# A change to a kernel

A Trainium2 kernel in raw Bass. Each change is traced through the code before it is run; then its result is given, and at the end why.

## The inputs

From the reference program:

~~~python
kernel_name = 'mk_seq_postln_d1_jaxref_r4_90f13b'
_drawn_inputs = setup_inputs
def setup_inputs(seed: int=0):
    np.random.seed(seed)
    _w = jnp.asarray
    def _L0_attn_setup():
        import jax, jax.numpy as jnp
        import numpy as np
        B, L, D = (8, 1024, 256)
        K = 32
        key = jax.random.key(seed)
        kx, kw, kb = jax.random.split(key, 3)
        x = jax.random.normal(kx, (B, L, D), dtype=jnp.float32)
        W = jax.random.normal(kw, (K, D), dtype=jnp.float32) * 0.02
        b = jax.random.normal(kb, (K,), dtype=jnp.float32) * 0.02
        return {'x': x, 'W': W, 'b': b}
    _L0_attn_in = _L0_attn_setup()
    def _L0_ffn_setup():
        import jax, jax.numpy as jnp
        import numpy as np
        E, K = (8, 2)
        DM, DE = (256, 704)
        B, S = (1, 512)
        EPS = 1e-06
        def _rmsnorm(x, w):
            var = jnp.mean(jnp.square(x), axis=-1, keepdims=True)
            return x * jax.lax.rsqrt(var + EPS) * w
        key = jax.random.key(seed)
        kx, kg, k1, k2, k3 = jax.random.split(key, 5)
        def kaiming_uniform(k, shape, fan_in):
            bound = 1.0 / np.sqrt(fan_in)
            return jax.random.uniform(k, shape, jnp.float32, -bound, bound)
        return {'x': jax.random.normal(kx, (B, S, DM), jnp.float32), 'gate_w': kaiming_uniform(kg, (E, DM), DM), 'rms_w': jnp.ones((DM,), jnp.float32), 'W1': kaiming_uniform(k1, (E, DE, DM), DE * DM), 'W2': kaiming_uniform(k2, (E, DE, DM), DE * DM), 'W3': kaiming_uniform(k3, (E, DM, DE), DM * DE)}
    _L0_ffn_in = _L0_ffn_setup()
    _d = {'L0_attn_x': _L0_attn_in['x'], 'L0_attn_W': _L0_attn_in['W'], 'L0_attn_b': _L0_attn_in['b'], 'L0_ffn_gate_w': _L0_ffn_in['gate_w'], 'L0_ffn_rms_w': _L0_ffn_in['rms_w'], 'L0_ffn_W1': _L0_ffn_in['W1'], 'L0_ffn_W2': _L0_ffn_in['W2'], 'L0_ffn_W3': _L0_ffn_in['W3']}
    _x0 = _d['L0_attn_x']
    _d['L0_attn_x'] = jax.random.normal(jax.random.fold_in(jax.random.key(seed), 1), (4, 1024, 256), dtype=_x0.dtype)
    del _x0
    return _d
def setup_inputs(seed=0):
    import zlib
    import numpy as np
    out = dict(_drawn_inputs(seed))
    spreads = {'L0_ffn_rms_w': (1.0, 0.6)}
    factors = {'L0_attn_b': 8.0,
     'L0_ffn_gate_w': 64.0,
     'L0_ffn_W1': 64.0,
     'L0_ffn_W2': 64.0,
     'L0_ffn_W3': 64.0}
    for name, (base, spread) in spreads.items():
        noise = np.random.default_rng([zlib.crc32(name.encode()), seed]).standard_normal(out[name].shape)
        drawn = base * np.exp(spread * noise) if base else spread * noise
        out[name] = jnp.asarray(drawn.astype(out[name].dtype))
    for name, factor in factors.items():
        out[name] = (out[name] * factor).astype(out[name].dtype)
    return out
~~~

## The kernel

This version passes the check below.

~~~python
import concourse.bass as bass
from concourse import mybir
from contextlib import ExitStack
F32 = mybir.dt.float32
BF16 = mybir.dt.bfloat16
I32 = mybir.dt.int32
U32 = mybir.dt.uint32
ALU = mybir.AluOpType
ACT = mybir.ActivationFunctionType
AXX = mybir.AxisListType.X
P = 128
class Chain:
    def __init__(self, eng, sem):
        self.eng, self.sem, self.n, self.shift = eng, sem, 0, None
    def link(self, ins):
        ins.then_inc(self.sem, 1)
        self.n += 1
        self.eng.wait_ge(self.sem, self.n if self.shift is None else self.shift + self.n)
    def enter(self, i, per):
        self.start, self.per, self.shift = self.n, per, i * per
    def leave(self, rounds):
        assert self.n == self.start + self.per, (self.n - self.start, self.per)
        self.n, self.shift = self.start + self.per * rounds, None
def build(nc, x, x_t, band_w_t, band_b, gate_w_t, rms_w, w12, w3_main, w3_tail, out):
    B, L, D = x.shape
    KB = band_b.shape[1]
    E = gate_w_t.shape[1]
    TAIL = w3_tail.shape[1]
    N = B * L
    NT = N // P
    TB = L // P
    KC = D // P
    DE = w12.shape[2] // (2 * KC)
    TOPK = 2
    NC = TOPK * NT
    ST = NC + E - 1
    PAIRS = (ST - 3) // 2
    HALF = DE // 2
    FC = (DE + P - 1) // P
    FOFF = [f * P for f in range(FC - 1)] + [DE - P]
    BW = 160
    EW = 2 * KC * DE
    EW3 = FC * D
    LN_EPS, RMS_EPS = 1e-5, 1e-6
    RB = 8
    assert ST % 2 == 1 and E == 8 and B % 2 == 0 and TB % 4 == 0 and BW >= P + KB and TAIL == DE - (FC - 1) * P
    band_d = nc.dram_tensor("band_d", [NT, P * (BW + 1)], F32).ap()
    y_d = nc.dram_tensor("y_d", [N, D], F32).ap()
    moe_d = nc.dram_tensor("moe_d", [TOPK * N + P, D], F32).ap()
    x_rows = x.rearrange("b (j p) d -> b p j d", p=P)
    out_rows = out.rearrange("b (j p) d -> b p j d", p=P)
    moe_pairs = moe_d[0:TOPK * N, :].rearrange("(k t p) d -> t p k d", k=TOPK, p=P)
    with ExitStack() as ctx:
        def sb(name, shape, dt=F32):
            return ctx.enter_context(nc.sbuf_tensor(name, shape, dt))
        def sem(name):
            return ctx.enter_context(nc.semaphore(name))
        bank = [ctx.enter_context(nc.psum_tensor(f"bank{i}", [P, 512], F32)) for i in range(4)]
        up_ps = ctx.enter_context(nc.psum_tensor("up_ps", [P, 2, 512], F32))
        gate_ps = ctx.enter_context(nc.psum_tensor("gate_ps", [P, 2, 512], F32))
        w12_sb = sb("w12_sb", [P, E * EW])
        w3_sb = sb("w3_sb", [P, E * EW3])
        xt_sb = [w12_sb[:, (E - 2) * EW + p * KC * L:(E - 2) * EW + (p + 1) * KC * L]
                 .rearrange("p (c l) -> p c l", c=KC) for p in range(2)]
        assert 2 * KC * L <= 2 * EW
        tok = sb("tok", [P, B * (TB + 1), D])
        ident = sb("ident", [P, P])
        tri = sb("tri", [P, P], BF16)
        ones = sb("ones", [P, P], BF16)
        zero_b = sb("zero_b", [P, 2 * ST], BF16)
        zeros = sb("zeros", [P, BW + 1])
        iota_p = sb("iota_p", [P, P], BF16)
        iota_s = sb("iota_s", [P, ST], BF16)
        iota_e = sb("iota_e", [P, E])
        row_1 = sb("row_1", [P, 1])
        combo = sb("combo", [P, NC])
        band_wt = sb("band_wt", [P, KC, KB])
        gate_wt = sb("gate_wt", [P, KC, E])
        bias_sb = sb("bias_sb", [P, KB])
        rms_sb = sb("rms_sb", [P, D])
        stats = sb("stats", [P, NT, 6])
        mean = sb("mean", [P, NT])
        rstd = sb("rstd", [P, NT])
        var = sb("var", [P, NT])
        root = sb("root", [P, NT])
        tmp = sb("tmp", [P, NT])
        shift = sb("shift", [P, NT])
        ssq = sb("ssq", [P, NT])
        soft_s = sb("soft_s", [P, TB])
        rl_sb = sb("rl_sb", [P, TB, E])
        top_v = sb("top_v", [P, TB, 8])
        top_i = sb("top_i", [P, TB, 8], U32)
        val = sb("val", [P, NT, TOPK])
        idx_f = sb("idx_f", [P, NT, TOPK])
        mix_w = sb("mix_w", [P, TOPK, NT])
        seg = [sb(f"seg{q}", [P, E]) for q in range(2)]
        seg_n = sb("seg_n", [P, E])
        seg_i = sb("seg_i", [P, E], I32)
        pos_f = sb("pos_f", [P, NC])
        pos_i = sb("pos_i", [P, NC], I32)
        part_i = sb("part_i", [P, NC], I32)
        lo_f = sb("lo_f", [P, NC])
        hi_f = sb("hi_f", [P, NC])
        list_f = sb("list_f", [P, ST])
        list_z = sb("list_z", [P, ST])
        dst_i = sb("dst_i", [P, ST], I32)
        src_i = sb("src_i", [P, ST], I32)
        owner = sb("owner", [P, ST], I32)
        gat_i = [sb(f"gat_i{q}", [P, 1], I32) for q in range(2)]
        sca_i = [sb(f"sca_i{q}", [P, 1], I32) for q in range(2)]
        arena = sb("arena", [P, 3900])
        def carve(at, sizes):
            views = []
            for n, dt, pattern, dims in sizes:
                words = n if dt in (F32, I32) else n // 2
                v = arena[:, at:at + words]
                v = v if dt == F32 else v.bitcast(dt)
                views.append(v.rearrange(pattern, **dims) if pattern else v)
                at += words
            assert at <= 3900, at
            return views
        a = carve(0, [(D, F32, None, {})] * 4 + [(D, F32, "p (c n) -> p c n", dict(c=KC))] * 2
                  + [(TB * KB, F32, "p (j k) -> p j k", dict(k=KB))] * 2
                  + [(2 * P, F32, None, {})] * 6)
        y_sb, yt_sb, prob, band_sb, band_t = a[0:4], a[4:6], a[6:8], a[8:12], a[12:14]
        a = carve(6 * D, [(NC * E, F32, "p (k t e) -> p k t e", dict(k=TOPK, e=E))]
                  + [(NT * E, F32, "p (t e) -> p t e", dict(e=E))] * 2
                  + [(NT * E, BF16, "p (t e) -> p t e", dict(e=E))]
                  + [(P, BF16, None, {})] * RB + [(2 * ST, BF16, "p (a j) -> p a j", dict(a=2))] * RB)
        chosen, scan, picked, oh_lo, oh_hi = a[0], a[1:3], a[3], a[4:4 + RB], a[4 + RB:]
        own_cmp = carve(6 * D, [(ST * E, F32, "p (j e) -> p j e", dict(e=E))])[0]
        a = carve(0, [(D, F32, None, {})] * 2 + [(D, F32, "p (c n) -> p c n", dict(c=KC))] * 2
                  + [(D, F32, None, {})] * 2 + [(DE, F32, None, {})] * 2
                  + [(FC * P, F32, "p (f n) -> p f n", dict(n=P))])
        yg, ygt, o_sb, silu_sb, hid, hid_t = a[0:2], a[2:4], a[4:6], a[6], a[7], a[8]
        pair = carve(0, [(TOPK * D, F32, "p (k d) -> p k d", dict(k=TOPK))] * 4)
        square = carve(14 * D, [(D, F32, None, {})])[0]
        zero_ready = sem("zero_ready")
        const_ready = sem("const_ready")
        consts_in = sem("consts_in")
        band_zeroed = sem("band_zeroed")
        x_in = sem("x_in")
        xt_in = [sem(f"xt_in{q}") for q in range(2)]
        logits_ready = sem("logits_ready")
        logits_used = sem("logits_used")
        shifted = sem("shifted")
        exp_done = sem("exp_done")
        prob_ready = sem("prob_ready")
        skewed = [sem(f"skewed{q}") for q in range(2)]
        band_in = [sem(f"band_in{q}") for q in range(4)]
        bandt_ready = sem("bandt_ready")
        bandt_done = sem("bandt_done")
        mixed = sem("mixed")
        mix_used = sem("mix_used")
        dve_chain = sem("dve_chain")
        dve_tick = sem("dve_tick")
        var_ready = sem("var_ready")
        root_ready = sem("root_ready")
        z_ready = sem("z_ready")
        sq_done = sem("sq_done")
        y_ready = sem("y_ready")
        y_out = [sem(f"y_out{q}") for q in range(4)]
        yt_ready = sem("yt_ready")
        yt_done = sem("yt_done")
        routed = sem("routed")
        router_used = sem("router_used")
        gap_ready = sem("gap_ready")
        gap_exp = sem("gap_exp")
        picked_ready = sem("picked_ready")
        ranks_ready = sem("ranks_ready")
        onehot_ready = sem("onehot_ready")
        onehot_used = sem("onehot_used")
        list_ready = sem("list_ready")
        lists_done = sem("lists_done")
        w3_zeroed = sem("w3_zeroed")
        weights_in = sem("weights_in")
        table_warm = sem("table_warm")
        gat_copied = sem("gat_copied")
        dst_copied = sem("dst_copied")
        pool_tick = sem("pool_tick")
        gathered = [sem(f"gathered{q}") for q in range(2)]
        ygt_ready = sem("ygt_ready")
        ygt_done = sem("ygt_done")
        hid_ps_ready = sem("hid_ps_ready")
        silu_done = sem("silu_done")
        hid_done = sem("hid_done")
        hidt_ready = sem("hidt_ready")
        hidt_done_a = sem("hidt_done_a")
        hidt_done_b = sem("hidt_done_b")
        o_ps_ready = sem("o_ps_ready")
        o_done = sem("o_done")
        scattered = sem("scattered")
        pair_in = [sem(f"pair_in{q}") for q in range(4)]
        pair_used = sem("pair_used")
        var2_ready = sem("var2_ready")
        root2_ready = sem("root2_ready")
        shift_ready = sem("shift_ready")
        normed = sem("normed")
        res_out = sem("res_out")
        block = ctx.enter_context(nc.Block())
        @block.sync
        def _(sp):
            for q in range(4):
                sp.sem_inc(y_out[q], 16)
            sp.dma_start(band_wt[:], band_w_t.rearrange("(c p) k -> p c k", p=P)).then_inc(consts_in, 16)
            sp.dma_start(bias_sb[:], band_b.to_broadcast([P, KB])).then_inc(consts_in, 16)
            sp.dma_start(gate_wt[:], gate_w_t.rearrange("(c p) e -> p c e", p=P)).then_inc(consts_in, 16)
            sp.dma_start(rms_sb[:], rms_w.to_broadcast([P, D])).then_inc(consts_in, 16)
            for b in range(B):
                if b >= 2:
                    sp.wait_ge(logits_ready, b - 1)
                sp.dma_start(xt_sb[b % 2], x_t[:, b * L:(b + 1) * L].rearrange("(c p) l -> p c l", p=P)) \
                    .then_inc(xt_in[b % 2], 16)
                sp.dma_start(tok[:, b * (TB + 1):b * (TB + 1) + TB, :], x_rows[b]).then_inc(x_in, 16)
            def weights(e):
                sp.dma_start(w12_sb[:, e * EW:(e + 1) * EW], w12[e]).then_inc(weights_in, 16)
                sp.dma_start(w3_sb[:, e * EW3:(e + 1) * EW3 - D], w3_main[e]).then_inc(weights_in, 16)
                sp.dma_start(w3_sb[P - TAIL:P, (e + 1) * EW3 - D:(e + 1) * EW3], w3_tail[e]).then_inc(weights_in, 16)
            sp.wait_ge(w3_zeroed, 1)
            for q in range(2):
                sp.wait_ge(skewed[q], 16 + 16 * (B // 2))
            for q in range(4):
                sp.dma_start(band_sb[q][:, 0:BW], band_d[q:q + 1, 0:P * BW].rearrange("a (p c) -> p (a c)", p=P)) \
                    .then_inc(band_in[q], 16)
            with sp.Fori(1, NT // 4) as i:
                for q in range(4):
                    sp.wait_ge(bandt_ready, i * 4 + (q - 3))
                    sp.dma_start(band_sb[q][:, 0:BW],
                                 band_d[bass.ds(i * 4 + q, 1), 0:P * BW].rearrange("a (p c) -> p (a c)", p=P)) \
                        .then_inc(band_in[q], 16)
            for e in range(E):
                weights(e)
            with sp.Fori(0, NT // 4) as i:
                for q in range(4):
                    sp.wait_ge(y_ready, i * 4 + (q + 1))
                    sp.dma_start(y_d[bass.ds((i * 4 + q) * P, P), :], y_sb[q]).then_inc(y_out[q], 16)
            sp.wait_ge(scattered, 16 * ST)
            with sp.Fori(0, B) as b:
                for j in range(TB):
                    sp.wait_ge(pair_used, b * TB + (j + 1))
                    sp.dma_start(pair[j % 4], moe_pairs[bass.ds(b * TB + j, 1)].rearrange("a p k d -> p (a k) d")) \
                        .then_inc(pair_in[j % 4], 16)
            with sp.Fori(0, B) as b:
                sp.wait_ge(normed, b * TB + TB)
                sp.dma_start(out_rows[bass.ds(b, 1)].rearrange("a p j d -> p (a j) d"),
                             tok[:, bass.ds(b * (TB + 1), TB), :]).then_inc(res_out, 16)
            sp.wait_ge(res_out, 16 * B)
        @block.gpsimd
        def _(pool):
            pool.memset(zeros[:], 0.0).then_inc(zero_ready, 1)
            for t in (ident, tri, zero_b):
                pool.memset(t[:], 0.0).then_inc(zero_ready, 1)
            for b in range(B):
                pool.memset(tok[:, b * (TB + 1) + TB, :], 0.0).then_inc(zero_ready, 1)
            for q in range(4):
                pool.memset(band_sb[q][:, BW:2 * P], 0.0).then_inc(zero_ready, 1)
            pool.memset(w3_sb[0:P - TAIL, :].rearrange("p (e f d) -> p e f d", e=E, f=FC)[:, :, FC - 1, :], 0.0) \
                .then_inc(w3_zeroed, 1)
            pool.memset(ones[:], 1.0).then_inc(const_ready, 1)
            for t, step, base, down in ((iota_p, 1, 0, 0), (iota_s, 1, 0, 0), (iota_e, 1, 0, 0),
                                        (row_1, 1, 1, 1), (combo, 1, 0, 0)):
                pool.iota(t[:], pattern=[[step, t.shape[1]]], base=base, channel_multiplier=down,
                          allow_small_or_imprecise_dtypes=True).then_inc(const_ready, 1)
            pool.wait_ge(zero_ready, 4 + B + 4)
            pool.affine_select(out=ident[:], in_=ident[:], compare_op=ALU.not_equal, fill=1.0, base=0,
                               pattern=[[-1, P]], channel_multiplier=1).then_inc(const_ready, 1)
            pool.affine_select(out=tri[:], in_=tri[:], compare_op=ALU.is_ge, fill=1.0, base=0,
                               pattern=[[-1, P]], channel_multiplier=1).then_inc(const_ready, 1)
            def gather(n, q, first=False):
                if not first:
                    pool.wait_ge(ygt_ready, n - 1)
                pool.tensor_copy(gat_i[q][:], src_i[:, bass.ds(n, 1)]).then_inc(gat_copied, 1)
                pool.wait_ge(gat_copied, n + 1)
                pool.sem_inc(pool_tick, 1)
                pool.indirect_dma_start(out=yg[q], out_offset=None, in_=y_d[:, :],
                                        in_offset=bass.IndirectOffsetOnAxis(ap=gat_i[q][:], axis=0)) \
                    .then_inc(gathered[q], 16)
            def scatter(n, q, first=False):
                if not first:
                    pool.wait_ge(scattered, n * 16)
                pool.tensor_copy(sca_i[q][:], dst_i[:, bass.ds(n, 1)]).then_inc(dst_copied, 1)
                pool.wait_ge(dst_copied, n + 1)
                pool.wait_ge(o_done, n + 1)
                pool.sem_inc(pool_tick, 1)
                pool.indirect_dma_start(out=moe_d[:, :],
                                        out_offset=bass.IndirectOffsetOnAxis(ap=sca_i[q][:], axis=0),
                                        in_=o_sb[q], in_offset=None).then_inc(scattered, 16)
            for q in range(4):
                pool.wait_ge(y_out[q], 16 + 16 * (NT // 4))
            pool.wait_ge(lists_done, 1)
            gather(0, 0, first=True)
            gather(1, 1, first=True)
            gather(2, 0)
            scatter(0, 0, first=True)
            gather(3, 1)
            scatter(1, 1)
            gather(4, 0)
            scatter(2, 0)
            with pool.Fori(1, PAIRS) as i:
                gather(i * 2 + 3, 1)
                scatter(i * 2 + 1, 1)
                gather(i * 2 + 4, 0)
                scatter(i * 2 + 2, 0)
            scatter(ST - 2, 1)
            scatter(ST - 1, 0)
        @block.scalar
        def _(act):
            act.wait_ge(zero_ready, 1)
            act.dma_start(band_d.rearrange("t (p c) -> p t c", p=P),
                          zeros[:].rearrange("p (a c) -> p a c", a=1).to_broadcast([P, NT, BW + 1])) \
                .then_inc(band_zeroed, 16)
            for q in range(2):
                act.sem_inc(skewed[q], 16)
            act.activation(root[:, 0:1], zeros[:, 0:1], ACT.Exp).then_inc(table_warm, 1)
            act.wait_ge(band_zeroed, 16)
            with act.Fori(0, B // 2) as i:
                for q in range(2):
                    b = i * 2 + q
                    act.wait_ge(shifted, b + 1)
                    act.activation(prob[q], prob[q], ACT.Exp).then_inc(exp_done, 1)
                    act.wait_ge(prob_ready, b + 1)
                    act.dma_start(band_d[bass.ds(b * TB, TB), :].rearrange("j (p c) -> p j c", p=P)[:, :, 0:KB],
                                  prob[q]).then_inc(skewed[q], 16)
            with act.Fori(0, NT // 2) as i:
                for q in range(2):
                    act.wait_ge(bandt_ready, i * 2 + (q + 1))
                    act.activation(band_t[q], bank[q][:, 0:2 * P], ACT.Copy).then_inc(bandt_done, 1)
            act.wait_ge(var_ready, 1)
            act.activation(root[:], var[:], ACT.Sqrt).then_inc(root_ready, 1)
            with act.Fori(0, B) as b:
                for j in range(TB):
                    act.wait_ge(z_ready, b * TB + (j + 1))
                    act.activation(square, tok[:, bass.ds(b * (TB + 1) + j, 1), :].rearrange("p a d -> p (a d)"),
                                   ACT.Square, accum_out=ssq[:, bass.ds(b * TB + j, 1)]).then_inc(sq_done, 1)
                    act.wait_ge(sq_done, b * TB + (j + 1))
            act.wait_ge(var_ready, 2)
            act.activation(root[:], var[:], ACT.Sqrt).then_inc(root_ready, 1)
            with act.Fori(0, NT // 2) as i:
                for q in range(2):
                    act.wait_ge(yt_ready, i * 2 + (q + 1))
                    act.activation(yt_sb[q].rearrange("p c n -> p (c n)"), bank[q][:, 0:D], ACT.Copy) \
                        .then_inc(yt_done, 1)
            act.wait_ge(gap_ready, 1)
            act.activation(root[:], var[:], ACT.Exp).then_inc(gap_exp, 1)
            act.wait_ge(lists_done, 1)
            act.activation(root[:, 0:1], zeros[:, 0:1], ACT.Silu).then_inc(table_warm, 1)
            def ygt_copy(n, q):
                act.wait_ge(ygt_ready, n + 1)
                act.activation(ygt[q].rearrange("p c n -> p (c n)"), bank[0][:, 0:D], ACT.Copy).then_inc(ygt_done, 1)
            def silu(n):
                act.wait_ge(hid_ps_ready, n + 1)
                act.activation(silu_sb.rearrange("p (a n) -> p a n", a=2), up_ps[:, :, 0:HALF], ACT.Silu) \
                    .then_inc(silu_done, 1)
            def hidt_copy(n):
                act.wait_ge(hidt_ready, n + 1)
                act.activation(hid_t[:, 4:FC, :].rearrange("p f n -> p (f n)"), bank[2][:, 0:(FC - 4) * P], ACT.Copy) \
                    .then_inc(hidt_done_b, 1)
            def out_copy(n, q, first=False):
                act.wait_ge(o_ps_ready, n + 1)
                if not first:
                    act.wait_ge(scattered, n * 16 - 16)
                act.activation(o_sb[q], bank[3][:, 0:D], ACT.Copy).then_inc(o_done, 1)
            ygt_copy(0, 0)
            ygt_copy(1, 1)
            silu(0)
            hidt_copy(0)
            ygt_copy(2, 0)
            silu(1)
            out_copy(0, 0, first=True)
            def tile_pair(i, first=False):
                for u in range(2):
                    n = i * 2 + (1 + u)
                    hidt_copy(n)
                    ygt_copy(n + 2, 1 - u)
                    silu(n + 1)
                    out_copy(n, 1 - u, first=first and u == 0)
            tile_pair(0, first=True)
            with act.Fori(1, PAIRS) as i:
                tile_pair(i)
            hidt_copy(ST - 2)
            silu(ST - 1)
            out_copy(ST - 2, 1)
            hidt_copy(ST - 1)
            out_copy(ST - 1, 0)
            act.activation(root[:, 0:1], zeros[:, 0:1], ACT.Sqrt).then_inc(table_warm, 1)
            act.wait_ge(table_warm, 3)
            with act.Fori(0, B) as b:
                act.wait_ge(var2_ready, b + 1)
                act.activation(root[:, bass.ds(b * TB, TB)], var[:, bass.ds(b * TB, TB)], ACT.Sqrt) \
                    .then_inc(root2_ready, 1)
                act.wait_ge(shift_ready, b + 1)
                for j in range(TB):
                    row = tok[:, bass.ds(b * (TB + 1) + j, 1), :].rearrange("p a d -> p (a d)")
                    act.activation(row, row, ACT.Identity, scale=rstd[:, bass.ds(b * TB + j, 1)],
                                   bias=shift[:, bass.ds(b * TB + j, 1)]).then_inc(normed, 1)
        @block.vector
        def _(dve):
            chain = Chain(dve, dve_chain)
            link = chain.link
            def wide(ap, n):
                m = ap.shape[1]
                return ap.rearrange("p (m o) -> p m o", o=1).to_broadcast([P, m, n])
            def tile_of(b, j):
                return tok[:, bass.ds(b * (TB + 1) + j, 1), :].rearrange("p a d -> p (a d)")
            def col(t, at, n=1):
                return t[:, bass.ds(at, n)]
            def moments(at, n, eps):
                st = stats[:, bass.ds(at, n), :]
                even, odd = st[:, :, 1], st[:, :, 4]
                m, v, t = col(mean, at, n), col(var, at, n), col(tmp, at, n)
                link(dve.tensor_tensor(m, even, odd, ALU.add))
                dve.tensor_scalar(m, m, 0.5, None, ALU.mult)
                link(dve.tensor_tensor(t, even, odd, ALU.subtract))
                link(dve.scalar_tensor_tensor(out=t, in0=t, scalar=0.25, in1=t, op0=ALU.mult, op1=ALU.mult))
                link(dve.tensor_tensor(v, st[:, :, 2], st[:, :, 5], ALU.add))
                link(dve.scalar_tensor_tensor(out=v, in0=v, scalar=1.0 / D, in1=t, op0=ALU.mult, op1=ALU.add))
                return dve.tensor_scalar(v, v, eps, None, ALU.add)
            def inverse_root(at, n):
                r, v, t = col(rstd, at, n), col(var, at, n), col(tmp, at, n)
                link(dve.reciprocal(r, col(root, at, n)))
                link(dve.tensor_tensor(t, r, r, ALU.mult))
                link(dve.tensor_tensor(t, t, v, ALU.mult))
                link(dve.tensor_scalar(t, t, -0.5, 1.5, ALU.mult, ALU.add))
                link(dve.tensor_tensor(r, r, t, ALU.mult))
            dve.sem_inc(logits_used, 2)
            dve.sem_inc(mix_used, 2)
            dve.sem_inc(router_used, 1)
            dve.sem_inc(pair_used, 4)
            dve.wait_ge(consts_in, 64)
            with dve.Fori(0, B // 2) as i:
                chain.enter(i, 10)
                for q in range(2):
                    b = i * 2 + q
                    dve.wait_ge(logits_ready, b + 1)
                    dve.wait_ge(skewed[q], i * 16 + 16)
                    ins = dve.tensor_tensor(prob[q], bank[q][:, 0:TB * KB].rearrange("p (j k) -> p j k", k=KB),
                                            bias_sb[:].rearrange("p (o k) -> p o k", o=1).to_broadcast([P, TB, KB]),
                                            ALU.add)
                    link(ins)
                    link(dve.tensor_reduce(soft_s[:], prob[q], AXX, ALU.max))
                    dve.sem_inc(logits_used, 1)
                    dve.tensor_tensor(prob[q], prob[q], wide(soft_s[:], KB), ALU.subtract).then_inc(shifted, 1)
                    dve.wait_ge(exp_done, b + 1)
                    link(dve.tensor_reduce(soft_s[:], prob[q], AXX, ALU.add))
                    link(dve.reciprocal(soft_s[:], soft_s[:]))
                    link(dve.tensor_tensor(prob[q], prob[q], wide(soft_s[:], KB), ALU.mult))
                    dve.sem_inc(prob_ready, 1)
                chain.leave(B // 2)
            dve.wait_ge(x_in, 16 * B)
            with dve.Fori(0, B) as b:
                for j in range(TB):
                    t = b * TB + j
                    dve.wait_ge(mixed, t + 1)
                    dve.tensor_tensor(tile_of(b, j), tile_of(b, j), bank[2 + j % 2][:, 0:D], ALU.add) \
                        .then_inc(mix_used, 1)
                    dve.wait_ge(mix_used, t + 3)
                    dve.bn_stats(stats[:, bass.ds(t, 1), :].rearrange("p a s -> p (a s)"), tile_of(b, j)) \
                        .then_inc(dve_chain, 1)
            chain.n += NT
            dve.wait_ge(dve_chain, chain.n)
            moments(0, NT, LN_EPS).then_inc(var_ready, 1)
            dve.wait_ge(root_ready, 1)
            inverse_root(0, NT)
            with dve.Fori(0, B) as b:
                for j in range(TB):
                    t = b * TB + j
                    dve.tensor_scalar(tile_of(b, j), tile_of(b, j), col(mean, t), col(rstd, t),
                                      ALU.subtract, ALU.mult).then_inc(z_ready, 1)
            dve.wait_ge(z_ready, NT)
            dve.wait_ge(sq_done, NT)
            dve.tensor_scalar(var[:], ssq[:], 1.0 / D, RMS_EPS, ALU.mult, ALU.add).then_inc(var_ready, 1)
            dve.wait_ge(root_ready, 2)
            inverse_root(0, NT)
            with dve.Fori(0, B) as b:
                chain.enter(b, 3)
                for j in range(TB):
                    t = b * TB + j
                    dve.wait_ge(y_out[j % 4], b * (TB // 4 * 16) + (16 + 16 * (j // 4)))
                    dve.wait_ge(routed, t + 1)
                    dve.scalar_tensor_tensor(out=y_sb[j % 4], in0=tile_of(b, j), scalar=col(rstd, t), in1=rms_sb[:],
                                             op0=ALU.mult, op1=ALU.mult).then_inc(y_ready, 1)
                dve.wait_ge(routed, b * TB + (TB + 4))
                link(dve.tensor_copy(rl_sb[:], up_ps[:, 0, 0:TB * E].rearrange("p (j e) -> p j e", e=E)))
                dve.sem_inc(router_used, 1)
                for j in range(TB):
                    last = dve.max(top_v[:, j, :], rl_sb[:, j, :])
                link(last)
                dve.sem_inc(dve_tick, 1)
                for j in range(TB):
                    last = dve.max_index(top_i[:, j, :], top_v[:, j, :], rl_sb[:, j, :])
                link(last)
                dve.tensor_copy(val[:, bass.ds(b * TB, TB), :], top_v[:, :, 0:TOPK])
                dve.tensor_copy(idx_f[:, bass.ds(b * TB, TB), :], top_i[:, :, 0:TOPK])
            chain.leave(B)
            link(dve.tensor_copy(tmp[:], rstd[:]))
            dve.tensor_tensor(var[:], val[:, :, 1], val[:, :, 0], ALU.subtract).then_inc(gap_ready, 1)
            for k in range(TOPK):
                link(dve.tensor_tensor(chosen[:, k], wide(idx_f[:, :, k], E),
                                       iota_e[:].rearrange("p (o e) -> p o e", o=1).to_broadcast([P, NT, E]),
                                       ALU.is_equal))
            dve.tensor_tensor(picked, chosen[:, 0], chosen[:, 1], ALU.add).then_inc(picked_ready, 1)
            dve.wait_ge(gap_exp, 1)
            link(dve.tensor_scalar(tmp[:], root[:], 2.0, 2.0, ALU.mult, ALU.add))
            link(dve.reciprocal(mix_w[:, 0, :], tmp[:]))
            link(dve.tensor_tensor(mix_w[:, 1, :], root[:], mix_w[:, 0, :], ALU.mult))
            dve.wait_ge(ranks_ready, 1)
            ranks = gate_ps[:, 0, 0:NT * E].rearrange("p (t e) -> p t e", e=E)
            totals = gate_ps[:, 0, NT * E:2 * NT * E].rearrange("p (t e) -> p t e", e=E)
            link(dve.tensor_copy(scan[0], totals))
            now, step = 0, 1
            while step < NT:
                dve.tensor_copy(scan[1 - now][:, 0:step, :], scan[now][:, 0:step, :])
                link(dve.tensor_tensor(scan[1 - now][:, step:, :], scan[now][:, step:, :], scan[now][:, :NT - step, :],
                                       ALU.add))
                now, step = 1 - now, step * 2
            link(dve.tensor_scalar(seg_n[:], scan[now][:, NT - 1, :], float(P - 1), None, ALU.add))
            link(dve.tensor_copy(seg_i[:], seg_n[:]))
            link(dve.tensor_scalar(seg_i[:], seg_i[:], 7, None, ALU.arith_shift_right))
            link(dve.tensor_copy(seg_n[:], seg_i[:]))
            link(dve.tensor_copy(seg[0][:], seg_n[:]))
            cur, step = 0, 1
            while step < E:
                dve.tensor_copy(seg[1 - cur][:, 0:step], seg[cur][:, 0:step])
                link(dve.tensor_tensor(seg[1 - cur][:, step:], seg[cur][:, step:], seg[cur][:, :E - step], ALU.add))
                cur, step = 1 - cur, step * 2
            link(dve.tensor_tensor(seg_n[:], seg[cur][:], seg_n[:], ALU.subtract))
            link(dve.tensor_scalar(seg[1 - cur][:], seg_n[:], float(P), None, ALU.mult))
            link(dve.tensor_tensor(scan[now], scan[now], totals, ALU.subtract))
            link(dve.tensor_tensor(scan[now], scan[now], ranks, ALU.add))
            link(dve.tensor_tensor(scan[now], scan[now],
                                   seg[1 - cur][:].rearrange("p (o e) -> p o e", o=1).to_broadcast([P, NT, E]), ALU.add))
            for k in range(TOPK):
                link(dve.tensor_tensor(chosen[:, k], chosen[:, k], scan[now], ALU.mult))
                link(dve.tensor_reduce(pos_f[:, k * NT:(k + 1) * NT], chosen[:, k], AXX, ALU.add))
            link(dve.tensor_copy(pos_i[:], pos_f[:]))
            link(dve.tensor_scalar(part_i[:], pos_i[:], P - 1, None, ALU.bitwise_and))
            link(dve.tensor_copy(lo_f[:], part_i[:]))
            link(dve.tensor_scalar(part_i[:], pos_i[:], 7, None, ALU.arith_shift_right))
            link(dve.tensor_copy(hi_f[:], part_i[:]))
            with dve.Fori(0, NC // RB) as i:
                for q in range(RB):
                    c = i * RB + q
                    dve.wait_ge(onehot_used, c + 1)
                    dve.tensor_scalar(oh_lo[q], iota_p[:], col(lo_f, c), None, ALU.is_equal)
                    dve.tensor_scalar(oh_hi[q][:, 0, :], iota_s[:], col(hi_f, c), col(combo, c),
                                      ALU.is_equal, ALU.mult)
                    dve.tensor_scalar(oh_hi[q][:, 1, :], iota_s[:], col(hi_f, c), row_1[:],
                                      ALU.is_equal, ALU.mult).then_inc(onehot_ready, 1)
            dve.wait_ge(list_ready, 1)
            lists = gate_ps[:, 1, 0:2 * ST].rearrange("p (a j) -> p a j", a=2)
            link(dve.tensor_scalar(list_z[:], lists[:, 1, :], 0.0, row_1[:], ALU.is_equal, ALU.mult))
            link(dve.tensor_scalar(list_f[:], lists[:, 1, :], 0.0, float(TOPK * N), ALU.is_equal, ALU.mult))
            link(dve.tensor_tensor(list_f[:], list_f[:], list_z[:], ALU.add))
            link(dve.tensor_tensor(list_f[:], list_f[:], lists[:, 1, :], ALU.add))
            link(dve.tensor_scalar(list_z[:], lists[:, 0, :], float(P), -1.0, ALU.mult, ALU.add))
            link(dve.tensor_tensor(list_f[:], list_f[:], list_z[:], ALU.add))
            link(dve.tensor_copy(dst_i[:], list_f[:]))
            dve.tensor_scalar(src_i[:], dst_i[:], N - 1, None, ALU.bitwise_and)
            link(dve.tensor_tensor(own_cmp, wide(iota_s[:], E),
                                   seg_n[:].rearrange("p (o e) -> p o e", o=1).to_broadcast([P, ST, E]), ALU.is_ge))
            link(dve.tensor_reduce(list_f[:], own_cmp, AXX, ALU.add))
            link(dve.tensor_scalar(list_f[:], list_f[:], -1.0, None, ALU.add))
            dve.tensor_copy(owner[:], list_f[:]).then_inc(lists_done, 1)
            def gated(n):
                dve.wait_ge(silu_done, n + 1)
                dve.tensor_tensor(hid.rearrange("p (a n) -> p a n", a=2), silu_sb.rearrange("p (a n) -> p a n", a=2),
                                  gate_ps[:, :, 0:HALF], ALU.mult).then_inc(hid_done, 1)
            def hidt_copy(n):
                dve.wait_ge(hidt_ready, n + 1)
                dve.tensor_copy(hid_t[:, 0:4, :].rearrange("p f n -> p (f n)"), bank[1][:]).then_inc(hidt_done_a, 1)
            gated(0)
            hidt_copy(0)
            gated(1)
            with dve.Fori(0, PAIRS) as i:
                for u in range(2):
                    hidt_copy(i * 2 + (1 + u))
                    gated(i * 2 + (2 + u))
            hidt_copy(ST - 2)
            gated(ST - 1)
            hidt_copy(ST - 1)
            with dve.Fori(0, B) as b:
                chain.enter(b, 2 * TB + 1 + 5 + 5 + 1)
                for j in range(TB):
                    t = b * TB + j
                    buf = pair[j % 4]
                    dve.wait_ge(pair_in[j % 4], b * (TB // 4 * 16) + (16 + 16 * (j // 4)))
                    link(dve.scalar_tensor_tensor(out=tile_of(b, j), in0=buf[:, 0, :],
                                                  scalar=mix_w[:, 0, bass.ds(t, 1)], in1=tile_of(b, j),
                                                  op0=ALU.mult, op1=ALU.add))
                    link(dve.scalar_tensor_tensor(out=tile_of(b, j), in0=buf[:, 1, :],
                                                  scalar=mix_w[:, 1, bass.ds(t, 1)], in1=tile_of(b, j),
                                                  op0=ALU.mult, op1=ALU.add))
                    dve.sem_inc(pair_used, 1)
                    last = dve.bn_stats(stats[:, bass.ds(t, 1), :].rearrange("p a s -> p (a s)"), tile_of(b, j))
                link(last)
                moments(b * TB, TB, LN_EPS / 4).then_inc(var2_ready, 1)
                dve.wait_ge(root2_ready, b + 1)
                inverse_root(b * TB, TB)
                cs = col(shift, b * TB, TB)
                link(dve.tensor_tensor(cs, col(mean, b * TB, TB), col(rstd, b * TB, TB), ALU.mult))
                dve.tensor_scalar(cs, cs, -1.0, None, ALU.mult).then_inc(shift_ready, 1)
            chain.leave(B)
        @block.tensor
        def _(pe):
            pe.sem_inc(routed, 4)
            pe.sem_inc(onehot_used, RB)
            pe.wait_ge(const_ready, 8)
            pe.wait_ge(consts_in, 64)
            with pe.Fori(0, B // 2) as i:
                for q in range(2):
                    pe.wait_ge(xt_in[q], i * 16 + 16)
                    pe.wait_ge(logits_used, i * 2 + (q + 1))
                    for j in range(TB):
                        for c in range(KC):
                            last = pe.matmul(bank[q][:, j * KB:(j + 1) * KB], xt_sb[q][:, c, j * P:(j + 1) * P],
                                             band_wt[:, c, :], start=(c == 0), stop=(c == KC - 1))
                    last.then_inc(logits_ready, 1)
            def band_transposes(b, j):
                pe.wait_ge(band_in[j % 4], b * (TB // 4 * 16) + (16 + 16 * (j // 4)))
                for h in range(2):
                    last = pe.transpose(bank[j % 2][:, h * P:(h + 1) * P], band_sb[j % 4][:, h * P:(h + 1) * P], ident[:])
                last.then_inc(bandt_ready, 1)
            pe.wait_ge(logits_used, 2 + B)
            pe.wait_ge(x_in, 16 * B)
            pe.wait_ge(zero_ready, 4 + B + 4)
            with pe.Fori(0, B) as b:
                band_transposes(b, 0)
                for j in range(TB):
                    t = b * TB + j
                    if j + 1 < TB:
                        band_transposes(b, j + 1)
                    pe.wait_ge(bandt_done, t + 1)
                    pe.wait_ge(mix_used, t + 1)
                    for h in range(2):
                        last = pe.matmul(bank[2 + j % 2][:, 0:D], band_t[j % 2][:, h * P:(h + 1) * P],
                                         tok[:, bass.ds(b * (TB + 1) + (j + h), 1), :].rearrange("p a d -> p (a d)"),
                                         start=(h == 0), stop=(h == 1))
                    last.then_inc(mixed, 1)
            def y_transposes(b, j):
                pe.wait_ge(y_ready, b * TB + (j + 1))
                for c in range(KC):
                    last = pe.transpose(bank[j % 2][:, c * P:(c + 1) * P], y_sb[j % 4][:, c * P:(c + 1) * P], ident[:])
                last.then_inc(yt_ready, 1)
            with pe.Fori(0, B) as b:
                y_transposes(b, 0)
                pe.wait_ge(router_used, b + 1)
                for j in range(TB):
                    if j + 1 < TB:
                        y_transposes(b, j + 1)
                    pe.wait_ge(yt_done, b * TB + (j + 1))
                    for c in range(KC):
                        last = pe.matmul(up_ps[:, 0, j * E:(j + 1) * E], yt_sb[j % 2][:, c, :], gate_wt[:, c, :],
                                         start=(c == 0), stop=(c == KC - 1))
                    last.then_inc(routed, 1)
            pe.wait_ge(picked_ready, 1)
            flat = picked.rearrange("p t e -> p (t e)")
            pe.matmul(gate_ps[:, 0, 0:NT * E], tri[:], flat, start=True, stop=True)
            pe.matmul(gate_ps[:, 0, NT * E:2 * NT * E], ones[:], flat, start=True, stop=True).then_inc(ranks_ready, 1)
            lists = gate_ps[:, 1, 0:2 * ST]
            pe.matmul(lists, zero_b[:, 0:P], zero_b[:], start=True, stop=False)
            with pe.Fori(0, NC // RB) as i:
                for q in range(RB):
                    pe.wait_ge(onehot_ready, i * RB + (q + 1))
                    pe.matmul(lists, oh_lo[q], oh_hi[q].rearrange("p a j -> p (a j)"), start=False, stop=False) \
                        .then_inc(onehot_used, 1)
            pe.matmul(lists, zero_b[:, 0:P], zero_b[:], start=False, stop=True).then_inc(list_ready, 1)
            def transpose_rows(q, rnd):
                pe.wait_ge(gathered[q], rnd * 16 + 16)
                for c in range(KC):
                    last = pe.transpose(bank[0][:, c * P:(c + 1) * P], yg[q][:, c * P:(c + 1) * P], ident[:])
                last.then_inc(ygt_ready, 1)
            def up_and_gate(n, q):
                e = pe.value_load(owner[0:1, bass.ds(n, 1)], min_val=0, max_val=E - 1)
                pe.wait_ge(ygt_done, n + 1)
                for m, ps in ((0, up_ps), (1, gate_ps)):
                    for h in range(2):
                        for c in range(KC):
                            last = pe.matmul(ps[:, h, 0:HALF], ygt[q][:, c, :],
                                             w12_sb[:, bass.ds(e * EW + ((m * KC + c) * DE + h * HALF), HALF)],
                                             start=(c == 0), stop=(c == KC - 1))
                last.then_inc(hid_ps_ready, 1)
            def transpose_hidden(n):
                pe.wait_ge(hid_done, n + 1)
                for f in range(FC):
                    ps = bank[1 + f // 4][:, f % 4 * P:(f % 4 + 1) * P]
                    last = pe.transpose(ps, hid[:, FOFF[f]:FOFF[f] + P], ident[:])
                last.then_inc(hidt_ready, 1)
            def down(n, first=False):
                e = pe.value_load(owner[0:1, bass.ds(n, 1)], min_val=0, max_val=E - 1)
                pe.wait_ge(hidt_done_a, n + 1)
                pe.wait_ge(hidt_done_b, n + 1)
                if not first:
                    pe.wait_ge(o_done, n)
                for f in range(FC):
                    last = pe.matmul(bank[3][:, 0:D], hid_t[:, f, :], w3_sb[:, bass.ds(e * EW3 + f * D, D)],
                                     start=(f == 0), stop=(f == FC - 1))
                last.then_inc(o_ps_ready, 1)
            pe.wait_ge(lists_done, 1)
            pe.wait_ge(weights_in, 16 * 3 * E)
            transpose_rows(0, 0)
            pe.wait_ge(ygt_done, 1)
            transpose_rows(1, 0)
            up_and_gate(0, 0)
            transpose_hidden(0)
            up_and_gate(1, 1)
            transpose_rows(0, 1)
            down(0, first=True)
            with pe.Fori(0, PAIRS) as i:
                for u in range(2):
                    n = i * 2 + (1 + u)
                    transpose_hidden(n)
                    up_and_gate(n + 1, u)
                    transpose_rows(1 - u, i + (1 + u))
                    down(n)
            transpose_hidden(ST - 2)
            up_and_gate(ST - 1, 0)
            down(ST - 2)
            transpose_hidden(ST - 1)
            down(ST - 1)
def kernel(L0_attn_x, L0_attn_W, L0_attn_b, L0_ffn_gate_w, L0_ffn_rms_w, L0_ffn_W1, L0_ffn_W2, L0_ffn_W3):
    import numpy as np
    import concourse.bacc as bacc
    from concourse.bass_utils import run_bass_kernel_spmd
    x = np.asarray(L0_attn_x)
    D = x.shape[2]
    E, DE, _ = np.shape(L0_ffn_W1)
    kc, main = D // P, DE // P * P
    both = np.stack([np.asarray(L0_ffn_W1), np.asarray(L0_ffn_W2)], axis=1)
    w12 = both.transpose(0, 3, 1, 2).reshape(E, kc, P, 2, DE).transpose(0, 2, 3, 1, 4).reshape(E, P, 2 * kc * DE)
    w3 = np.asarray(L0_ffn_W3).transpose(0, 2, 1)
    w3_main = w3[:, :main].reshape(E, main // P, P, D).transpose(0, 2, 1, 3).reshape(E, P, main // P * D)
    arrays = {
        "x": x,
        "x_t": x.reshape(-1, D).T,
        "band_w_t": np.asarray(L0_attn_W).T,
        "band_b": np.asarray(L0_attn_b)[None, :],
        "gate_w_t": np.asarray(L0_ffn_gate_w).T,
        "rms_w": np.asarray(L0_ffn_rms_w)[None, :],
        "w12": w12,
        "w3_main": w3_main,
        "w3_tail": w3[:, main:],
    }
    arrays = {k: np.ascontiguousarray(v) for k, v in arrays.items()}
    nc = bacc.Bacc("TRN2", target_bir_lowering=False, num_devices=1)
    args = [nc.dram_tensor(k, v.shape, mybir.dt.from_np(v.dtype), kind="ExternalInput").ap() for k, v in arrays.items()]
    out = nc.dram_tensor("out", x.shape, F32, kind="ExternalOutput").ap()
    build(nc, *args, out)
    return run_bass_kernel_spmd(nc, [arrays], core_ids=[0]).results[0]["out"]
~~~

## The check

Each version is built for the chip and then run in the instruction-level simulator with its race detector on. The run must end, and the outputs must be finite and agree with the reference within bounds. A version can fail by a data race, a semaphore race, a deadlock, NaN or inf, wrong values, a read of memory that it has not written, or a refusal by the build. The simulator fills memory that was never written with NaN and refuses most reads of bytes that still belong to an earlier tile.

## Change 1, to the kernel above

~~~diff
--- before.py
+++ after.py
@@ -492,7 +492,6 @@
                 dve.tensor_copy(val[:, bass.ds(b * TB, TB), :], top_v[:, :, 0:TOPK])
                 dve.tensor_copy(idx_f[:, bass.ds(b * TB, TB), :], top_i[:, :, 0:TOPK])
             chain.leave(B)
-            link(dve.tensor_copy(tmp[:], rstd[:]))
             dve.tensor_tensor(var[:], val[:, :, 1], val[:, :, 0], ALU.subtract).then_inc(gap_ready, 1)
             for k in range(TOPK):
                 link(dve.tensor_tensor(chosen[:, k], wide(idx_f[:, :, k], E),
~~~

### Trace

1. There is one hunk. It removes `link(dve.tensor_copy(tmp[:], rstd[:]))`, which stood after `chain.leave(B)` and before the `var` subtraction. It touches `tmp` (write), `rstd` (read), one increment of `dve_chain` and the wait that `link` issues on it. No shape, bank, DMA or other engine's line changes.

2. Is the removed data used? The next access to `tmp` is `link(dve.tensor_scalar(tmp[:], root[:], 2.0, 2.0, ALU.mult, ALU.add))`, which overwrites all of it from `root`. The last earlier use of `tmp` is in `inverse_root(0, NT)`, whose every instruction is linked. So the copied values were dead and no value is lost.

3. Do the counts on `dve_chain` still agree? With B=4, TB=8, NT=32, the softmax loop makes 10 links a trip for 2 trips: 20. The `bn_stats` loop adds 32: 52. `moments` has five links: 57. Two `inverse_root` calls add five each: 67. The router loop has three links a trip (`rl_sb` copy, last `max`, last `max_index`), 4 trips: 79. The removed link was number 80. Now the k=0 `chosen` comparison increments to 80 and waits for 80. `link` counts when code is built, and the last `chain.enter` takes `self.start` from the current `n`, so later thresholds all drop by one with the increments. No wait is left short.

4. Does any other engine depend on that link? Only the vector block waits on `dve_chain`. The scalar engine waits on `gap_ready`, incremented by the `var` subtraction, which remains. The counting closes without a deadlock.

5. What did the wait cover? The router trip ends with `link(last)` for `max_index`, then `dve.tensor_copy(val[:, bass.ds(b * TB, TB), :], top_v[:, :, 0:TOPK])` and `dve.tensor_copy(idx_f[...], top_i[:, :, 0:TOPK])`. Neither copy carries an increment or is followed by a wait.
 Trip b=0 writes `val` tiles 0..7; trip b=1 then links its `rl_sb` copy at 71, a later instruction on the same strict FIFO queue, so that wait covers trip 0's copies. Trip b=2 likewise covers trip 1, and b=3 covers trip 2.
 Trip b=3 writes tiles 24..31 after the wait for 79. The first later wait used to be the one for 80, on the removed copy.

6. What follows these copies now? Next is `dve.tensor_tensor(var[:], val[:, :, 1], val[:, :, 0], ALU.subtract)`, which reads all 32 tiles of `val`, 24..31 included, with no wait between. After it comes the `chosen[:, 0]` comparison, which reads `idx_f[:, :, 0]`, tiles 24..31 again written by an uncovered copy. Its own link waits only after it is issued. The k=1 comparison is behind that wait and is covered.

7. Could the end of the loop order them? `chain.leave(B)` only does arithmetic in Python. The vector block itself places `dve.wait_ge(dve_chain, chain.n)` after the `bn_stats` loop and `dve.wait_ge(z_ready, NT)` after the z loop before reading their results. The printed lines give no wait at this exit.

8. Does the engine's own order suffice? The Trainium skill's Vector engine page says that the DRAIN does not make a same-engine read-after-write safe and that a semaphore is needed. It also reports that one intervening DVE op removed the stale read on the chip; the `idx_f` copy intervenes for `val`, and the subtraction intervenes for `idx_f`. That measurement bears on stale values on silicon, while the check asks for an ordering between the accesses. None is expressed: the last satisfied threshold, 79, is reached before either copy issues.

9. Remaining hazards: the `var` write follows the scalar engine's second Sqrt read, ordered by `dve.wait_ge(root_ready, 2)`. The `chosen` area shares the arena with `prob` and band views, whose accesses end long before. These close unchanged.

10. Weighing: the removed copy was dead as data but was the only completion wait after the last `val` and `idx_f` copies. The unordered read of `val[:, 24:32, :]` by the `var` subtraction occurs on every schedule, with `idx_f` just behind it. Values may well come out right, so the forecast is a data race reported by the detector.

Verdict before the run: it fails with a data race (chance of passing: 6 in 100).

### Result

The version failed with a data race.

~~~text
RaceCondition: Single-core race (core 0)
READ(val) without proper synchronization with prior op WRITE(val) which is DVE instruction #245, but this READ is only synchronized with DVE instructions through #244.
Prior Instruction I-1554 : DVE TensorCopy out=[dt.float32@val_set:R[DVE_tmp_1559][[64, 128], [1, 16]]] in=[dt.float32@top_v_set:[[64, 128], [8, 8], [1, 2]]] 
Current Instruction I-1566 : DVE TensorTensor out=[dt.float32@var_set:[[32, 128], [1, 32]]] in=[dt.float32@val_set+1:[[64, 128], [2, 32]], dt.float32@val_set:[[64, 128], [2, 32]]] op=AluOpType.subtract  update:S[gap_ready]++1
~~~

## Trying a fix

Steps 5 and 6 found it: DVE instruction #245, the last `val` copy, is behind #244, the final wait's limit, when the `var` subtraction reads `val`. Linking the `idx_f` copy covers both copies without restoring the dead one; the loop then has four links a trip.

~~~diff
--- before.py
+++ after.py
@@ -473,5 +473,5 @@
             inverse_root(0, NT)
             with dve.Fori(0, B) as b:
-                chain.enter(b, 3)
+                chain.enter(b, 4)
                 for j in range(TB):
                     t = b * TB + j
@@ -491,5 +491,5 @@
                 link(last)
                 dve.tensor_copy(val[:, bass.ds(b * TB, TB), :], top_v[:, :, 0:TOPK])
-                dve.tensor_copy(idx_f[:, bass.ds(b * TB, TB), :], top_i[:, :, 0:TOPK])
+                link(dve.tensor_copy(idx_f[:, bass.ds(b * TB, TB), :], top_i[:, :, 0:TOPK]))
             chain.leave(B)
             dve.tensor_tensor(var[:], val[:, :, 1], val[:, :, 0], ALU.subtract).then_inc(gap_ready, 1)
~~~

Each trip now ends by waiting for the `idx_f` copy, and the `val` copy precedes it on the same in-order queue, as it preceded the removed link. The count leaves the loop at 67 + 4 * 4 = 83, and `chain.leave(B)` checks four links. The new waits depend only on vector work, so they bring no cycle. The chief risk is a miscounted threshold, which the arithmetic excludes. Chance of passing: 96 in 100.

The patched version passed the check.

The run confirms that the link on the `idx_f` copy orders both first reads and that four links a trip keep the counts in step; the patched version was not run on a chip. The patch cures the fault and leaves the dead copy out. It gives up a little freedom: trips 0 to 2 now also wait at their end, though the last copies alone needed it. One wait after `chain.leave(B)`, on a counted `idx_f` increment, would also serve.

## Why change 1 failed

The rule that decides the case: a Vector instruction that reads what an earlier one wrote needs a completion wait or an explicit drain between them, even on the same in-order queue. It comes from the message and from the Trainium skill's Vector engine page. Before the change, the removed copy's link stood behind both unlinked copies and ahead of their first reads. That page also reports that one intervening op removed the stale read, so harm on a chip is unclear (not run).

The trace in hindsight. The forecast was right, and step 6 decided it; the count of 79 in step 3 holds.

Step 10 is wrong in one phrase: "the only completion wait after the last `val` and `idx_f` copies". The k=0 `chosen` link waits later; the removed link was the only wait between these copies and their first reads. This does not alter the finding.

The second exposed read, of `idx_f`, was not reported; in the patched version the added link covers it.

To carry over. When a seemingly dead linked instruction is removed, check which earlier unlinked writes on the same Vector queue only its wait covered, above all those of a loop's last trip, which no next trip covers.
